# A change to a kernel

A Trainium2 kernel in raw Bass. Each change is traced through the code before it is run; then its result is given, and at the end why.

## The inputs

From the reference program:

~~~python
kernel_name = 'mk_seq_postln_d2_jaxref_r4_c0d7a4'
~~~

The reference program's inputs, by name, type and shape:

~~~text
L0_attn_x: float32 [4, 1024, 256]
L0_attn_Wq: float32 [256, 256]
L0_attn_Wk: float32 [256, 256]
L0_attn_Wv: float32 [256, 256]
L0_attn_Wo: float32 [256, 256]
L0_attn_Wg: float32 [16, 256]
L0_attn_bg: float32 [16]
L0_ffn_router_DE: float32 [256, 8]
L0_ffn_w_in_shared_FD: float32 [512, 256]
L0_ffn_w_out_shared_DF: float32 [256, 512]
L0_ffn_w_swiglu_FD: float32 [512, 256]
L0_ffn_w_in_eDF: float32 [8, 256, 512]
L0_ffn_w_swiglu_eDF: float32 [8, 256, 512]
L0_ffn_w_out_eFD: float32 [8, 512, 256]
L1_attn_Wk: float32 [256, 256]
L1_attn_bk: float32 [256]
L1_attn_Wq: float32 [256, 256]
L1_attn_bq: float32 [256]
L1_attn_Wv: float32 [256, 256]
L1_attn_bv: float32 [256]
L1_attn_Wlr: float32 [256, 1]
L1_attn_blr: float32 [1]
L1_attn_W1: float32 [256, 256]
L1_attn_b1: float32 [256]
L1_attn_W2: float32 [256, 256]
L1_attn_b2: float32 [256]
L1_ffn_W1: float32 [1024, 256]
L1_ffn_b1: float32 [1024]
L1_ffn_W2: float32 [256, 1024]
L1_ffn_b2: float32 [256]
~~~

## The kernel

This version passes the check below. Parts that the changes do not touch are left out, as marked.

~~~python
from contextlib import ExitStack
import concourse.bass as bass
from concourse import mybir
F32 = mybir.dt.float32
F32R = mybir.dt.float32r
BF16 = mybir.dt.bfloat16
I32 = mybir.dt.int32
U32 = mybir.dt.uint32
ALU = mybir.AluOpType
ACT = mybir.ActivationFunctionType
AX = mybir.AxisListType
P = 128
B, S, D = 4, 1024, 256
NTOK = B * S
NT = NTOK // P
NC = S // P
# ... lines 17 to 19 left out
F = 512
# ... lines 21 to 29 left out
    waits = [(sem, value if isinstance(value, int) else e.to_reg(value)) for sem, value in waits]
    e.wait_ge(mem["begun"], 1)
    for sem, value in waits:
# ... lines 33 to 47 left out
def build_attention(nc, io, mem):
    X, XT, ident = mem["X"], mem["XT"], mem["ident"]
    with ExitStack() as c2:
        def sb(name, shape, dt=F32):
            return c2.enter_context(nc.sbuf_tensor("a_" + name, shape, dt))
        def sem(name):
            return c2.enter_context(nc.semaphore("a_" + name))
        def psum(name, shape):
            return c2.enter_context(nc.psum_tensor("a_" + name, shape, F32))
# ... lines 57 to 84 left out
        mv = mem["mv"]
        shift = [sb(f"shift{p}", [P, B]) for p in range(2)]
        rstd = [sb(f"rstd{p}", [P, B]) for p in range(2)]
        nt, na = sb("nt", [P, B]), sb("na", [P, B])
# ... lines 89 to 104 left out
        o_ready, res_done, bn_done, ag_done, nw = (sem(k) for k in ("o_ready", "res_done", "bn_done", "ag_done", "nw"))
        sh_done, xn_done, xnt_ready, xnt_read, r_ready, r_read = (
            sem(k) for k in ("sh_done", "xn_done", "xnt_ready", "xnt_read", "r_ready", "r_read"))
        n_done, dg_done = sem("n_done"), sem("dg_done")
        id_done = sem("id_done")
        FIRST, LAST, SP_OPS = -5, NT + 1, 14
# ... lines 111 to 123 left out
        with nc.Block() as block:
            @block.sync
            def _(sp):
# ... lines 127 to 200 left out
            def _(pe):
# ... lines 202 to 245 left out
                def turn_x(j):
                    pe.wait_ge(xn_done, j + 1)
                    pe.wait_ge(v_read, 3 * min(j + 9, NT))
                    if j >= 1:
                        pe.wait_ge(xnt_read, j)
                    for g in range(G):
                        mm = pe.transpose(bV[:, HALF + g * P:HALF + (g + 1) * P], X[:, j, g * P:(g + 1) * P], ident[:, :])
                    mm.then_inc(xnt_ready, 1)
# ... lines 254 to 387 left out
            def _(act):
# ... lines 389 to 454 left out
                def normalize(j):
                    T, b = divmod(j, 4)
                    act.wait_ge(sh_done, T + 1)
                    act.activation(X[:, j, :], X[:, j, :], ACT.Identity, bias=shift[T % 2][:, b:b + 1], scale=rstd[T % 2][:, b:b + 1]).then_inc(xn_done, 1)
                def y_out(j):
# ... lines 460 to 509 left out
            def _(v):
# ... lines 511 to 611 left out
            def _(pool):
# ... lines 613 to 651 left out
def build_shared_and_routes(nc, io, mem):
    X, XT, Win_s, Wsw_s, Wout, Wout_s = mem["X"], mem["XT"], mem["Win_s"], mem["Wsw_s"], mem["Wout"], mem["Wout_s"]
    FC, RING, NS = F // P, 6, NB - 1
    with ExitStack() as c2:
        def sb(name, shape, dt=F32):
            return c2.enter_context(nc.sbuf_tensor("r_" + name, shape, dt))
        def sem(name):
            return c2.enter_context(nc.semaphore("r_" + name))
        def bank(name):
            return c2.enter_context(nc.psum_tensor("sh_" + name, [P, 512], F32))
# ... lines 662 to 682 left out
        RB = 2
# ... lines 684 to 691 left out
        bA, bB, bO = [bank("bA0"), bank("bA1")], [bank("bB0"), bank("bB1")], [bank("bO0"), bank("bO1")]
        w_in, dve, counted, gate_ready, cuts = sem("w_in"), sem("dve"), sem("counted"), sem("gate_ready"), sem("cuts")
        mx_done = sem("mx_done")
        wr_in, nw, ls_done, ln_done, lt_ready, lt_read, lr_ready, lr_read = (
# ... lines 696 to 699 left out
        mid_ready, sw_ready, silu_done, h_done, o_ready, o_read = (
            sem(k) for k in ("mid_ready", "sw_ready", "silu_done", "h_done", "o_ready", "o_read"))
        with nc.Block() as block:
            @block.sync
            def _(sp):
# ... lines 705 to 719 left out
            def _(pe):
                def up(i):
                    q, f = divmod(i, FC)
                    wait(pe, silu_done, i - 1)
                    for g in range(G):
                        mm = pe.matmul(bA[i % 2][:, :], Win_s[:, g, f * P:(f + 1) * P], XT[:, g, q * 512:(q + 1) * 512], start=(g == 0), stop=(g == G - 1))
                    mm.then_inc(mid_ready, 1)
                    wait(pe, h_done, i - 1)
                    for g in range(G):
                        mm = pe.matmul(bB[i % 2][:, :], Wsw_s[:, g, f * P:(f + 1) * P], XT[:, g, q * 512:(q + 1) * 512], start=(g == 0), stop=(g == G - 1))
                    mm.then_inc(sw_ready, 1)
                def down(q):
                    pe.wait_ge(h_done, FC * (q + 1))
                    if q == 0:
                        pe.wait_ge(ws_in, 16)
                    for k in range(4):
                        wait(pe, o_read, 2 * (q - 1) + k // 2 + 1)
                        if q == 0:
                            pe.wait_ge(lt_read, 2)
                        for f in range(FC):
                            mm = pe.matmul(bO[k // 2][:, (k % 2) * D:(k % 2 + 1) * D], hT[:, (FC * q + f) % RING, k * P:(k + 1) * P], Wout_s[:, f, :],
                                           start=(f == 0), stop=(f == FC - 1))
                        if k % 2 == 1:
                            mm.then_inc(o_ready, 1)
# ... lines 744 to 775 left out
            def _(act):
# ... lines 777 to 804 left out
            def _(v):
# ... lines 806 to 817 left out
                def residual(q):
                    v.wait_ge(row_ready, 8 * (q + 1))
                    for k in range(2):
                        v.wait_ge(o_ready, 2 * q + k + 1)
                        xk = X[:, 4 * q + 2 * k:4 * q + 2 * k + 2, :].rearrange("p t d -> p (t d)")
# ... lines 823 to 902 left out
            def _(pool):
# ... lines 904 to 909 left out
                mv, y = mem["mv"][(NC - 1) % 2], late_r[:, :]
# ... lines 911 to 929 left out
def build_expert_tiles(nc, mem, name_, count, shared, before={}, each={}, after={}):
    X, ident, Win, Wsw, Wout = mem["X"], mem["ident"], mem["Win"], mem["Wsw"], mem["Wout"]
    with ExitStack() as c2:
        def sb(name, shape, dt=F32):
            return c2.enter_context(nc.sbuf_tensor(name_ + name, shape, dt))
        def sem(name):
            return c2.enter_context(nc.semaphore(name_ + name))
        def bank(name):
            return c2.enter_context(nc.psum_tensor(name_ + name, [P, 512], F32))
# ... lines 939 to 944 left out
        bX, bA, bB, bH, bO = bank("bX"), bank("bA"), bank("bB"), bank("bH"), bank("bO")
        x_in, y_out = mem["x_in"], mem["y_out"]
        xt_ready, xt_read, mid_ready, sw_ready, silu_done, h_done, ht_ready, ht_read, o_ready, o_read = (
# ... lines 948 to 952 left out
        with nc.Block() as block:
            @block.sync
            def _(sp):
# ... lines 956 to 970 left out
            def _(pe):
# ... lines 972 to 1022 left out
            def _(act):
                if "act" in before:
                    before["act"](act)
                def body(n, m, turn):
# ... lines 1027 to 1034 left out
                    if has_(n, 2) and not shared:
# ... lines 1036 to 1038 left out
                        act.activation(yo[m % 2][:, :], bO[:, 0:D], ACT.Copy).then_inc(o_read, 1)
                run(act, body)
            @block.vector
            def _(v):
                if "v" in before:
                    before["v"](v)
                def body(n, m, turn):
                    if has_(n, 2):
                        v.wait_ge(ht_ready, n - 1)
                        wait(v, o_ready, n - 2)
                        v.tensor_copy(hT[:, :], bH[:, :]).then_inc(ht_read, 1)
# ... lines 1050 to 1056 left out
                    if has_(n, 2) and shared:
                        v.wait_ge(o_ready, n - 1)
                        xj = X[:, bass.ds(n - 2, 1), :].rearrange("p o d -> p (o d)")
                        v.tensor_tensor(xj, bO[:, 0:D], xj, ALU.add).then_inc(o_read, 1)
# ... lines 1061 to 1064 left out
            def _(pool):
# ... lines 1066 to 1069 left out
NB = NTOK // 512
# ... lines 1071 to 1075 left out
def build_memory(nc, io, mem):
    X, XT, ident, slot = mem["X"], mem["XT"], mem["ident"], mem["slot"]
    with ExitStack() as c2:
        def sb(name, shape, dt=F32):
            return c2.enter_context(nc.sbuf_tensor("m_" + name, shape, dt))
        def sem(name):
            return c2.enter_context(nc.semaphore("m_" + name))
        def bank(name):
            return c2.enter_context(nc.psum_tensor("m_" + name, [P, 512], F32))
# ... lines 1085 to 1089 left out
        bias = sb("bias", [P, 4, G])
# ... lines 1091 to 1093 left out
        stat, mv = sb("stat", [P, 4, 6]), sb("mv", [P, 4, 2])
        nt, na = sb("nt", [P, 4]), sb("na", [P, 4])
        rstd = [sb(f"rstd{p}", [P, 4]) for p in range(2)]
        shift = [sb(f"shift{p}", [P, 4]) for p in range(2)]
# ... lines 1098 to 1117 left out
        add1, add2, bn_done, ag_done, nw, sh_done = (sem(k) for k in ("add1", "add2", "bn_done", "ag_done", "nw", "sh_done"))
# ... lines 1119 to 1139 left out
        with nc.Block() as block:
            @block.sync
            def _(sp):
                for dst, name in ((Wk, "m_Wk"), (Wv, "m_Wv"), (W1, "m_W1")):
                    sp.dma_start(dst[:, :, :], io[name].rearrange("(g p) n -> p g n", p=P)).then_inc(w_in, 16)
                sp.dma_start(bias[:, :, :], io["m_bias"]).then_inc(w_in, 16)
# ... lines 1146 to 1165 left out
            def _(pe):
                def tokens(q):
                    return lambda i: XT[:, i, q * 512:(q + 1) * 512]
                def turn_x(q):
                    if q >= 2:
                        pe.wait_ge(td1_read, 2 * (q - 1))
                    b = pair(q - 1, TX)
                    for k in range(4):
                        pe.wait_ge(xn_done, 4 * q + k + 1)
                        for g in range(G):
                            mm = pe.transpose(b[g][:, k * P:(k + 1) * P], X[:, 4 * q + k, g * P:(g + 1) * P], ident[:, :])
                    mm.then_inc(tx_ready, 1)
# ... lines 1178 to 1195 left out
                def first(q):
                    pe.wait_ge(k_read, 2 * (q + 1))
                    pe.wait_ge(lr_read, q + 1)
                    plane(pe, pair(q - 1, Z1), W1, lambda i: h0[:, i, :]).then_inc(z1_ready, 1)
                def second(q):
                    if q >= 1:
                        pe.wait_ge(td2_read, 2 * q)
                    pe.wait_ge(h1_done, 2 * (q + 1))
                    plane(pe, pair(q, Z2), W2, lambda i: h1[:, i, :]).then_inc(z2_ready, 1)
# ... lines 1205 to 1301 left out
                pe.wait_ge(th0_read, 2 * NB)
                queries(0, pair(q, KEY))
                pe.wait_ge(td1_read, 2 * (NB - 1))
# ... lines 1305 to 1307 left out
                pe.wait_ge(th1_read, 2 * NB)
# ... lines 1309 to 1313 left out
                pe.wait_ge(td2_read, 2 * NB)
# ... lines 1315 to 1318 left out
            def _(act):
                def normalize(q):
                    act.wait_ge(sh_done, q + 1)
                    for k in range(4):
                        act.activation(X[:, 4 * q + k, :], X[:, 4 * q + k, :], ACT.Identity, bias=shift[q % 2][:, k:k + 1],
                                       scale=rstd[q % 2][:, k:k + 1]).then_inc(xn_done, 1)
# ... lines 1325 to 1328 left out
                def keys(q):
# ... lines 1330 to 1332 left out
                    for g in range(G):
                        act.activation(h0[:, g, :], pair(q - 1, KEY)[g][:, :], ACT.Identity, bias=bias[:, 0, g:g + 1]).then_inc(k_read, 1)
                def targets(q):
# ... lines 1336 to 1338 left out
                    for g in range(G):
                        act.activation(vb[:, g, :], pair(q - 1, VAL)[g][:, :], ACT.Identity, bias=bias[:, 1, g:g + 1]).then_inc(v_read, 1)
                def rates(q):
# ... lines 1342 to 1344 left out
                    act.activation(al4[:, :], pair(q - 1, LR)[0][:, 0:P], ACT.Sigmoid, bias=blr[:, 0:1]).then_inc(lr_read, 1)
                def first(q):
                    act.wait_ge(z1_ready, q + 1)
                    if q >= 1:
                        act.wait_ge(dv1_done, 2 * q)
                    for g in range(G):
                        act.activation(s1[:, g, :], pair(q - 1, Z1)[g][:, :], ACT.Sigmoid, bias=bias[:, 2, g:g + 1]).then_inc(s1_done, 1)
                def second(q):
                    act.wait_ge(z2_ready, q + 1)
                    if q >= 1:
                        act.wait_ge(dv2_done, 2 * q)
                    for g in range(G):
                        act.activation(s2[:, g, :], pair(q, Z2)[g][:, :], ACT.Sigmoid, bias=bias[:, 3, g:g + 1]).then_inc(s2_done, 1)
# ... lines 1358 to 1372 left out
                def queries(j, b):
                    act.wait_ge(q_ready, j + 1)
                    for g in range(G):
                        act.activation(XT[:, g, j * 512:(j + 1) * 512], b[g][:, :], ACT.Identity, bias=bq[:, g:g + 1]).then_inc(q_read, 1)
# ... lines 1377 to 1391 left out
                for q in range(NB - 1):
# ... lines 1393 to 1404 left out
                    if q == TERN:
                        act.wait_ge(gam_done, 2)
                        for k in range(2):
                            act.activation(raw[k], raw[k], ACT.Identity, bias=magic[:, 0:1], scale=gam[:, k:k + 1]).then_inc(tern, 1)
# ... lines 1409 to 1421 left out
            def _(v):
                def combine(q):
                    p, turn = q % 2, q // 2 + 1
                    x4 = X[:, 4 * q:4 * q + 4, :].rearrange("p t d -> p (t d)")
# ... lines 1426 to 1433 left out
                    for k in range(4):
                        v.bn_stats(stat[:, k, :], X[:, 4 * q + k, :]).then_inc(bn_done, 1)
                    v.wait_ge(bn_done, 4 * (q + 1))
                    if q >= 1:
                        v.wait_ge(sh_done, q)
                    for k in range(4):
                        v.bn_aggr(mv[:, k, :], stat[:, k, :]).then_inc(ag_done, 1)
                def scales(q):
                    v.wait_ge(ag_done, 4 * (q + 1))
                    if q >= 2:
                        v.wait_ge(xn_done, 4 * (q - 1))
                    rsqrt_group(v, nw, 12 * q, mv[:, :, 1], nt[:, :], na[:, :], rstd[q % 2][:, :])
                    v.wait_ge(nw, 12 * (q + 1))
                    v.scalar_tensor_tensor(out=shift[q % 2][:, :], in0=mv[:, :, 0], scalar=-1.0, in1=rstd[q % 2][:, :],
                                           op0=ALU.mult, op1=ALU.mult).then_inc(sh_done, 1)
                def first(q):
                    b = pair(q - 1, Z1)
                    for g in range(G):
# ... lines 1452 to 1454 left out
                        v.scalar_tensor_tensor(out=sl1[:, g, :], in0=b[g][:, :], scalar=bias[:, 2, g:g + 1], in1=s1[:, g, :],
# ... lines 1456 to 1468 left out
                    for g in range(G):
                        v.wait_ge(w1_done, 2 * q + g + 1)
                        v.tensor_tensor(dv1[:, g, :], s1[:, g, :], dv1[:, g, :], ALU.subtract).then_inc(dv1_done, 1)
                    v.wait_ge(v_read, 2 * (q + 1))
                    v.wait_ge(h1_done, 2 * (q + 1))
                    for g in range(G):
                        v.tensor_tensor(u[:, g, :], h1[:, g, :], vb[:, g, :], ALU.subtract).then_inc(u0_done, 1)
                def second(q):
                    b = pair(q, Z2)
                    for g in range(G):
# ... lines 1479 to 1481 left out
                        v.scalar_tensor_tensor(out=sl2[:, g, :], in0=b[g][:, :], scalar=bias[:, 3, g:g + 1], in1=s2[:, g, :],
# ... lines 1483 to 1496 left out
                    for g in range(G):
                        v.wait_ge(w2_done, 2 * q + g + 1)
                        v.tensor_tensor(dv2[:, g, :], s2[:, g, :], dv2[:, g, :], ALU.subtract).then_inc(dv2_done, 1)
# ... lines 1500 to 1530 left out
                def sum_weights():
                    v.wait_ge(tern_in, 32)
                    for k in range(2):
                        v.tensor_reduce(sums[:, k:k + 1], raw[k], AX.X, ALU.add, apply_absolute_value=True).then_inc(sums_done, 1)
# ... lines 1535 to 1551 left out
                scales(0)
                for k in range(2):
                    v.wait_ge(eo_ready, k + 1)
                    xk = X[:, 4 * (NB - 1) + 2 * k:4 * (NB - 1) + 2 * k + 2, :].rearrange("p t d -> p (t d)")
                    v.tensor_tensor(xk, ring[1][k][:, :], xk, ALU.add).then_inc(eo_read, 1)
                combine(1)
                scales(1)
                first(0)
                for q in range(NB):
                    second(q)
                    if q + 2 < NB:
                        combine(q + 2)
                        scales(q + 2)
# ... lines 1565 to 1569 left out
                    if q + 1 < NB:
                        first(q + 1)
# ... lines 1572 to 1586 left out
                v.wait_ge(bsum_done, NB)
                adamw(mem["bn"][:, :, :].rearrange("p k g -> p (k g)"), bias[:, 2:4, :].rearrange("p k g -> p (k g)"), bsum[:, :])
                v.wait_ge(g2_ready, NB)
                adamw(mem["W2n"][:, :, :].rearrange("p g d -> p (g d)"), W2[:, :, :].rearrange("p g d -> p (g d)"), gW[1][:, :])
                v.wait_ge(g1_ready, NB)
# ... lines 1592 to 1594 left out
            def _(pool):
# ... lines 1596 to 1598 left out
                    for k in range(2):
                        for t in range(4):
                            pool.indirect_dma_start(out=got[q % 2][k][:, t, :], out_offset=None, in_=mem["outs"],
                                                    in_offset=bass.IndirectOffsetOnAxis(ap=slot[:, k, 4 * q + t:4 * q + t + 1], axis=0)).then_inc(came[q % 2][k], 16)
                for p in range(2):
                    pool.wait_ge(mem["y_out"][p], 16 * len(range(p, NI, 2)))
                for q in range(NB):
                    fetch(q)
# ... lines 1607 to 1613 stand in the diff
        def sem(name):
            return c2.enter_context(nc.semaphore("q_" + name))
        def bank(name):
            return c2.enter_context(nc.psum_tensor("q_" + name, [P, 512], F32))
        Wq, bq = sb("Wq", [P, G, D]), sb("bq", [P, G])
# ... lines 1619 to 1625 stand in the diff
        rstd, shift = [sb(f"rstd{p}", [P, 8]) for p in range(2)], [sb(f"shift{p}", [P, 8]) for p in range(2)]
        RA, RB, bH, bO = ([bank(f"{k}0"), bank(f"{k}1")] for k in ("RA", "RB", "bH", "bO"))
        wq_in, b_in = sem("wq_in"), sem("b_in")
        q_ready, q_read, z1_ready, s1_done, sl1_done, h1_done = (sem(k) for k in ("q_ready", "q_read", "z1_ready", "s1_done", "sl1_done", "h1_done"))
        z2_ready, s2_done, sl2_done, h2_done, th_ready, res_done = (sem(k) for k in ("z2_ready", "s2_done", "sl2_done", "h2_done", "th_ready", "res_done"))
        tx_ready, hi_done, lo_done, u_ready, h_read, hl_done = (sem(k) for k in ("tx_ready", "hi_done", "lo_done", "u_ready", "h_read", "hl_done"))
# ... lines 1632 to 1639 stand in the diff
                sp.dma_start(Wq[:, :, :], io["m_Wq"].rearrange("(g p) n -> p g n", p=P)).then_inc(wq_in, 16)
                sp.dma_start(bq[:, :], io["m_bq"]).then_inc(wq_in, 16)
                sp.dma_start(b1[:, :], io["t_b1"]).then_inc(b_in, 16)
                sp.dma_start(b2[:, :], io["t_b2"].rearrange("(o n) -> o n", o=1).to_broadcast([P, D])).then_inc(b_in, 16)
# ... lines 1644 to 1653 stand in the diff
                def first(q):
                    if q >= AHEAD:
                        pe.wait_ge(q_read, 2 * (q + 1 - AHEAD))
                    if q >= 2:
                        pe.wait_ge(lo_done, 2 * (q - 1))
                    plane(pe, RA, W1n, lambda i: XT[:, i, q * 512:(q + 1) * 512]).then_inc(z1_ready, 1)
                def second(q):
                    if q >= 1:
                        pe.wait_ge(res_done, 2 * q)
                    pe.wait_ge(h1_done, 2 * (q + 1))
                    plane(pe, RB, W2n, lambda i: h1[:, i, :]).then_inc(z2_ready, 1)
                def queries(q, b):
                    if q == AHEAD:
                        pe.wait_ge(wq_in, 32)
                    plane(pe, b, Wq, lambda i: XT[:, i, q * 512:(q + 1) * 512]).then_inc(q_ready, 1)
                def turn_h(q):
                    pe.wait_ge(h2_done, 2 * (q + 1))
                    for k in range(4):
                        for g in range(G):
                            mm = pe.transpose(RB[k // 2][:, (k % 2) * D + g * P:(k % 2) * D + (g + 1) * P], h2[:, g, k * P:(k + 1) * P], ident[:, :])
                        if k % 2 == 1:
                            mm.then_inc(th_ready, 1)
                def turn_x(q):
                    if q + 1 < NB:
                        pe.wait_ge(sl1_done, 2 * (q + 2))
                    else:
                        pe.wait_ge(lo_done, 2 * q)
                    for k in range(4):
                        pe.wait_ge(xn_done, 4 * q + k + 1)
                        for g in range(G):
                            mm = pe.transpose(RA[g][:, k * P:(k + 1) * P], X[:, 4 * q + k, g * P:(g + 1) * P], ident[:, :])
                    mm.then_inc(tx_ready, 1)
                def up(q, f):
                    if f == 0:
                        pe.wait_ge(hi_done, 2 * (q + 1))
                        pe.wait_ge(lo_done, 2 * (q + 1))
# ... lines 1690 to 1700 stand in the diff
                    pe.wait_ge(hl_done, FC * q + f + 1)
                    if f == 0 and q >= 1:
# ... lines 1703 to 1714 stand in the diff
                        queries(5, bH)
                    if q == 1:
                        pe.wait_ge(q_read, 2)
                        queries(7, bH)
                    if block_of(q - 3):
                        down(q - 3, 6)
                        down(q - 3, 7)
                    if block_of(t):
                        up(t, 0)
                        up(t, 1)
                        up(t, 2)
                        up(t, 3)
                        down(t, 0)
                        down(t, 1)
                    if block_of(q - 1):
                        turn_x(q - 1)
                    if block_of(q):
                        second(q)
                    if q == 0:
                        queries(6, bO)
                    if block_of(t):
                        down(t, 2)
# ... lines 1737 to 1749 stand in the diff
                    act.wait_ge(z1_ready, q + 1)
                    if q >= 1:
                        act.wait_ge(sl1_done, 2 * q)
                    for g in range(G):
                        act.activation(s1[:, g, :], RA[g][:, :], ACT.Sigmoid, bias=bn[:, 0, g:g + 1]).then_inc(s1_done, 1)
                def second(q):
                    act.wait_ge(z2_ready, q + 1)
                    if q >= 1:
                        act.wait_ge(sl2_done, 2 * q)
                    for g in range(G):
                        act.activation(s2[:, g, :], RB[g][:, :], ACT.Sigmoid, bias=bn[:, 1, g:g + 1]).then_inc(s2_done, 1)
                def queries(q, n, b):
                    act.wait_ge(q_ready, n + 1)
                    for g in range(G):
                        act.activation(XT[:, g, q * 512:(q + 1) * 512], b[g][:, :], ACT.Identity, bias=bq[:, g:g + 1]).then_inc(q_read, 1)
                def x_hi(q):
                    act.wait_ge(tx_ready, q + 1)
                    for g in range(G):
                        act.activation(xr[q % 2][:, 0, g, :], RA[g][:, :], ACT.Copy).then_inc(hi_done, 1)
                def hidden(q, f):
                    n = FC * q + f
# ... lines 1771 to 1778 stand in the diff
                        act.activation(X[:, 4 * q + k, :], X[:, 4 * q + k, :], ACT.Identity, bias=shift[q % 2][:, k:k + 1],
                                       scale=rstd[q % 2][:, k:k + 1]).then_inc(xn_done, 1)
                def finish(q, lo, hi):
                    act.wait_ge(sh_done, q + 4)
                    p = (q + 3) % 2
# ... lines 1784 to 1790 stand in the diff
                    if q == 0:
                        act.wait_ge(wq_in, 32)
                        queries(5, 0, bH)
                    if block_of(q - 4):
                        finish(q - 4, 0, 2)
                    if block_of(t):
                        if t == 0:
# ... lines 1798 to 1813 stand in the diff
                    if block_of(t):
                        for f in range(4, FC):
# ... lines 1816 to 1821 stand in the diff
                    if q >= 1:
                        v.wait_ge(h1_done, 2 * q)
                    for g in range(G):
                        v.wait_ge(s1_done, 2 * q + g + 1)
                        v.scalar_tensor_tensor(out=sl[:, g, :], in0=RA[g][:, :], scalar=bn[:, 0, g:g + 1], in1=s1[:, g, :],
                                               op0=ALU.add, op1=ALU.mult).then_inc(sl1_done, 1)
                    if q >= 1:
                        v.wait_ge(h2_done, 2 * q)
                        v.wait_ge(z2_ready, q)
                    if q >= AHEAD:
                        v.wait_ge(q_read, 2 * (q + 1 - AHEAD))
                    for g in range(G):
                        v.wait_ge(sl1_done, 2 * q + g + 1)
                        v.tensor_tensor(h1[:, g, :], XT[:, g, q * 512:(q + 1) * 512], sl[:, g, :], ALU.add).then_inc(h1_done, 1)
                def second(q):
                    for g in range(G):
                        v.wait_ge(s2_done, 2 * q + g + 1)
                        v.scalar_tensor_tensor(out=sm[:, g, :], in0=RB[g][:, :], scalar=bn[:, 1, g:g + 1], in1=s2[:, g, :],
                                               op0=ALU.add, op1=ALU.mult).then_inc(sl2_done, 1)
                    if q >= 1:
                        v.wait_ge(th_ready, 2 * q)
                    for g in range(G):
                        v.wait_ge(sl2_done, 2 * q + g + 1)
                        v.tensor_tensor(h2[:, g, :], h1[:, g, :], sm[:, g, :], ALU.add).then_inc(h2_done, 1)
                def residual(q):
                    for k in range(2):
                        v.wait_ge(th_ready, 2 * q + k + 1)
                        xk = X[:, 4 * q + 2 * k:4 * q + 2 * k + 2, :].rearrange("p o d -> p (o d)")
                        v.tensor_tensor(xk, RB[k][:, :], xk, ALU.add).then_inc(res_done, 1)
                def add_out(q):
                    for k in range(2):
                        v.wait_ge(o_ready, 2 * q + k + 1)
                        v.wait_ge(b_done, q + 1)
                        xk = X[:, 4 * q + 2 * k:4 * q + 2 * k + 2, :].rearrange("p o d -> p (o d)")
                        v.tensor_tensor(xk, bO[k][:, :], xk, ALU.add).then_inc(out_done, 1)
                def add_b2(q):
# ... lines 1858 to 1860 left out
                    v.tensor_tensor(X[:, 4 * q:4 * q + 4, :], X[:, 4 * q:4 * q + 4, :], b2[:, :].unsqueeze(1).to_broadcast([P, 4, D]),
                                    ALU.add).then_inc(b_done, 1)
                def x_lo(q):
                    for g in range(G):
                        v.wait_ge(hi_done, 2 * q + g + 1)
                        v.tensor_tensor(xr[q % 2][:, 1, g, :], RA[g][:, :], xr[q % 2][:, 0, g, :], ALU.subtract).then_inc(lo_done, 1)
                def stats(q, base, src, bn_done, ag_done):
# ... lines 1868 to 1870 left out
                    for k in range(4):
                        v.bn_stats(stat[:, base + k, :], X[:, 4 * q + k, :]).then_inc(bn_done, 1)
                    v.wait_ge(bn_done, 4 * (q + 1))
                def gather_stats(q, base, ag_done):
                    for k in range(4):
                        v.bn_aggr(mv[:, base + k, :], stat[:, base + k, :]).then_inc(ag_done, 1)
                def scales(q):
                    lo = 0 if block_of(q) else 4
                    hi = 8 if block_of(q - 3) else 4
                    r, d = rstd[q % 2][:, lo:hi], shift[q % 2][:, lo:hi]
                    if block_of(q):
                        v.wait_ge(ag1_done, 4 * (q + 1))
                    if block_of(q - 3):
                        v.wait_ge(ag2_done, 4 * (q - 2))
                    if block_of(q - 2):
                        v.wait_ge(xn_done, 4 * (q - 1))
                    if block_of(q - 5):
                        v.wait_ge(yn_done, 4 * (q - 4))
                    rsqrt_group(v, nw, 12 * q, mv[:, lo:hi, 1], nt[:, lo:hi], na[:, lo:hi], r)
# ... lines 1890 to 1898 stand in the diff
                        v.wait_ge(sh_done, q)
# ... lines 1900 to 1922 stand in the diff
    def link(ins):
        nonlocal step
        step += 1
        ins.then_inc(sem, 1)
        if step < 12:
            v.wait_ge(sem, base + step)
    link(v.tensor_scalar(t, var, EPS, None, ALU.add))
    link(v.tensor_scalar(a.bitcast(I32), t.bitcast(I32), 1, None, ALU.arith_shift_right))
    link(v.tensor_scalar(y.bitcast(I32), a.bitcast(I32), -1.0, float(0x5F3759DF), ALU.mult, ALU.add))
    for _ in range(3):
        link(v.tensor_tensor(a, y, y, ALU.mult))
        link(v.scalar_tensor_tensor(out=a, in0=a, scalar=-0.5, in1=t, op0=ALU.mult, op1=ALU.mult))
        link(v.scalar_tensor_tensor(out=y, in0=a, scalar=1.5, in1=y, op0=ALU.add, op1=ALU.mult))
# ... lines 1936 to 1942 left out
def build(nc, io, out):
    with ExitStack() as ctx:
        def sb(name, shape, dt=F32):
            return ctx.enter_context(nc.sbuf_tensor(name, shape, dt))
        mem = {
            "X": sb("X", [P, NT, D]),
# ... lines 1949 to 1958 left out
            "ad": nc.dram_tensor("ad", (NB, 4, P), F32, kind="Internal").ap(),
            "ed": nc.dram_tensor("ed", (NC, B, 32, P), F32, kind="Internal").ap(),
        }
        mem["mv"] = [sb(f"mv{p}", [P, B, 2]) for p in range(2)]
        mem["yo"], mem["xg"] = ([mem["XT"][:, g, p * D:(p + 1) * D] for p in range(2)] for g in range(G))
        mem["x_in"], mem["y_out"] = ([ctx.enter_context(nc.semaphore(f"{k}{p}")) for p in range(2)] for k in ("x_in", "y_out"))
# ... lines 1965 to 1969 left out
        mem["Wout_s"] = shared.enter_context(nc.sbuf_tensor("Wout_s", [P, 4, D], F32))
        experts = ctx.enter_context(ExitStack())
        mem["Win"] = experts.enter_context(nc.sbuf_tensor("Win", [P, E8, G, F], F32))
        mem["Wsw"] = experts.enter_context(nc.sbuf_tensor("Wsw", [P, E8, G, F], F32))
        mem["Wout"] = experts.enter_context(nc.sbuf_tensor("Wout", [P, E8, 4, D], F32))
# ... lines 1975 to 1977 left out
        mem["ternary"] = sb("W1r", [P, G, 4 * D], F32R), sb("W2r", [P, 4 * D // P, D], F32R)
        mem["W1n"], mem["W2n"], mem["bn"] = sb("W1n", [P, G, D]), sb("W2n", [P, G, D]), sb("bn", [P, 2, G])
        build_memory(nc, io, mem)
        build_read_and_mlp(nc, io, mem, out)
def kernel(**inputs):
# ... lines 1983 to 1996 left out
    arrays = {
# ... lines 1998 to 2008 left out
        "m_bias": np.stack([columns(a[f"L1_attn_{k}"]) for k in ("bk", "bv", "b1", "b2")], axis=1),
# ... lines 2010 to 2028 left out
~~~

## The check

Each version is built for the chip and then run in the instruction-level simulator with its race detector on. The run must end, and the outputs must be finite and agree with the reference within bounds. A version can fail by a data race, a semaphore race, a deadlock, NaN or inf, wrong values, a read of memory that it has not written, or a refusal by the build. The simulator fills memory that was never written with NaN and refuses most reads of bytes that still belong to an earlier tile. The race detector takes semaphore waits and drains, with what follows from them, as order. Queue order serves between TensorE's matmuls and transposes, except in the row-tile case below; on another engine it does not order a compute instruction's write after an earlier compute instruction's read, whatever the distance. It also counts as data races, when nothing orders them, two engines on one PSUM bank and 32-partition quadrant, reads included; two matmuls from different row tiles of one tiling mode into one bank and quadrant; and two Pool instructions in which different Q7 cores both read or both write the same 16 partitions, the cores being counted from each operand's start partition. A wait on an engine's compute instruction covers its earlier compute instructions. Most reads of SBUF or PSUM bytes last written under another tensor's name are refused, padding included.

## Change 1, to the kernel above

~~~diff
--- before.py
+++ after.py
@@ -1607,7 +1607,7 @@
 def build_read_and_mlp(nc, io, mem, out):
     X, XT, ident, W1n, W2n, bn = mem["X"], mem["XT"], mem["ident"], mem["W1n"], mem["W2n"], mem["bn"]
     W1r, W2r = mem["ternary"]
-    FC, AHEAD = 4 * D // P, 5
+    FC, AHEAD, LAST = 4 * D // P, 5, NB - 1
     with ExitStack() as c2:
         def sb(name, shape, dt=F32):
             return c2.enter_context(nc.sbuf_tensor("q_" + name, shape, dt))
@@ -1619,7 +1619,7 @@
         b1, b2 = sb("b1", [P, FC]), sb("b2", [P, D])
         h1, h2, s1, s2, sl, sm = (sb(k, [P, G, 512]) for k in ("h1", "h2", "s1", "s2", "sl", "sm"))
         xr = [sb(f"xr{p}", [P, 2, G, 512], F32R) for p in range(2)]
-        hr = sb("hr", [P, 2, 4, 512], F32R)
+        hr = sb("hr", [P, 2, 8, 512], F32R)
         hf = [sb(f"hf{k}", [P, 512]) for k in range(2)]
         stat, mv = sb("stat", [P, 8, 6]), sb("mv", [P, 8, 2])
         nt, na = sb("nt", [P, 8]), sb("na", [P, 8])
@@ -1632,8 +1632,12 @@
         o_ready, b_done, out_done = sem("o_ready"), sem("b_done"), sem("out_done")
         bn1_done, ag1_done, bn2_done, ag2_done, nw, sh_done, xn_done, yn_done, y_out = (
             sem(k) for k in ("bn1_done", "ag1_done", "bn2_done", "ag2_done", "nw", "sh_done", "xn_done", "yn_done", "y_out"))
+        fin = [[sem(f"fin_{k}{h}") for k in ("bn", "ag", "nw", "sh", "yn")] for h in range(2)]
+        fin_last = sem("fin_last")
         def block_of(q):
             return 0 <= q < NB
+        def hidden_bank(q, f):
+            return (bH + RB)[f % 4] if q >= NB - 2 else bH[f % 2]
         with nc.Block() as block:
             @block.sync
             def _(sp):
@@ -1644,10 +1648,12 @@
                 for q in range(NB - 1):
                     sp.wait_ge(yn_done, 4 * (q + 1))
                     sp.dma_start(out[:, q * P:(q + 1) * P, :].rearrange("b p d -> p b d"), X[:, 4 * q:4 * q + 4, :]).then_inc(y_out, 16)
-                q = NB - 1
                 for k in range(4):
-                    sp.wait_ge(yn_done, 4 * q + k + 1)
-                    sp.dma_start(out[k, q * P:(q + 1) * P, :], X[:, 4 * q + k, :]).then_inc(y_out, 16)
+                    if k < 3:
+                        sp.wait_ge(fin[k // 2][4], k % 2 + 1)
+                    else:
+                        sp.wait_ge(fin_last, 1)
+                    sp.dma_start(out[k, LAST * P:NB * P, :], X[:, 4 * LAST + k, :]).then_inc(y_out, 16)
                 sp.wait_ge(y_out, 16 * (NB - 1 + 4))
             @block.tensor
             def _(pe):
@@ -1690,11 +1696,15 @@
                         if q == 0:
                             pe.wait_ge(q_read, 2 * (NB - AHEAD))
                     n = FC * q + f
-                    if n >= 2:
+                    if q == NB - 2 and f == 2:
+                        pe.wait_ge(res_done, 2 * NB)
+                    if q >= NB - 2 and n >= FC * (NB - 2) + 2:
+                        pe.wait_ge(h_read, n - 3)
+                    elif n >= 2:
                         pe.wait_ge(h_read, n - 1)
                     for g in range(G):
                         for part in range(2):
-                            mm = pe.matmul(bH[f % 2][:, :], W1r[:, g, f * P:(f + 1) * P], xr[q % 2][:, part, g, :],
+                            mm = pe.matmul(hidden_bank(q, f)[:, :], W1r[:, g, f * P:(f + 1) * P], xr[q % 2][:, part, g, :],
                                            start=(g == 0 and part == 0), stop=(g == G - 1 and part == 1))
                     mm.then_inc(u_ready, 1)
                 def down(q, f):
@@ -1703,12 +1713,70 @@
                         pe.wait_ge(out_done, 2 * q)
                     for k in range(4):
                         for part in range(2):
-                            mm = pe.matmul(bO[k // 2][:, (k % 2) * D:(k % 2 + 1) * D], hr[:, part, f % 4, k * P:(k + 1) * P], W2r[:, f, :],
+                            mm = pe.matmul(bO[k // 2][:, (k % 2) * D:(k % 2 + 1) * D], hr[:, part, f, k * P:(k + 1) * P], W2r[:, f, :],
                                            start=(f == 0 and part == 0 and k % 2 == 0), stop=(f == FC - 1 and part == 1), skip_group_check=True)
                         if f == FC - 1 and k % 2 == 1:
                             mm.then_inc(o_ready, 1)
-                for q in range(NB + 3):
+                def down_half(q, f, h):
+                    if h == 0:
+                        pe.wait_ge(hl_done, FC * q + f + 1)
+                    if f == 0:
+                        pe.wait_ge(out_done, 2 * (q - 1) + h + 1)
+                    for k in range(2):
+                        for part in range(2):
+                            mm = pe.matmul(bO[h][:, k * D:(k + 1) * D], hr[:, part, f, (2 * h + k) * P:(2 * h + k + 1) * P], W2r[:, f, :],
+                                           start=(f == 0 and part == 0 and k == 0), stop=(f == FC - 1 and part == 1), skip_group_check=True)
+                    if f == FC - 1:
+                        mm.then_inc(o_ready, 1)
+                def third():
+                    first(2)
+                    turn_h(1)
+                    for f in range(4):
+                        up(0, f)
+                    down(0, 0)
+                    second(2)
+                    down(0, 1)
+                    turn_x(1)
+                    down(0, 2)
+                    up(0, 4)
+                    down(0, 3)
+                    up(0, 5)
+                    turn_h(2)
+                    down(0, 4)
+                    up(0, 6)
+                    down(0, 5)
+                    up(0, 7)
+                def drain():
+                    t = NB - 2
+                    up(t, 0)
+                    down(t - 1, 6)
+                    up(t, 1)
+                    down(t - 1, 7)
+                    up(t, 2)
+                    up(t, 3)
+                    down(t, 0)
+                    turn_x(LAST)
+                    for f in range(1, 5):
+                        down(t, f)
+                        up(t, f + 3)
+                    down(t, 5)
+                    up(LAST, 0)
+                    up(LAST, 1)
+                    down(t, 6)
+                    up(LAST, 2)
+                    down(t, 7)
+                    up(LAST, 3)
+                    for f in range(FC):
+                        down_half(LAST, f, 0)
+                        if f + 4 < FC:
+                            up(LAST, f + 4)
+                    for f in range(FC):
+                        down_half(LAST, f, 1)
+                for q in range(NB):
                     t = q - 2
+                    if q == 2:
+                        third()
+                        continue
                     if block_of(q):
                         first(q)
                     if q == 0:
@@ -1737,13 +1805,14 @@
                         up(t, 4)
                         down(t, 3)
                         up(t, 5)
-                    if block_of(q):
+                    if q != 1:
                         turn_h(q)
                     if block_of(t):
                         down(t, 4)
                         up(t, 6)
                         down(t, 5)
                         up(t, 7)
+                drain()
             @block.scalar
             def _(act):
                 def first(q):
@@ -1771,8 +1840,8 @@
                     act.wait_ge(u_ready, n + 1)
                     if n >= 2:
                         act.wait_ge(hl_done, n - 1)
-                    act.activation(hf[f % 2][:, :], bH[f % 2][:, :], ACT.Relu, bias=b1[:, f:f + 1])
-                    act.activation(hr[:, 0, f % 4, :], bH[f % 2][:, :], ACT.Relu, bias=b1[:, f:f + 1]).then_inc(h_read, 1)
+                    act.activation(hf[f % 2][:, :], hidden_bank(q, f)[:, :], ACT.Relu, bias=b1[:, f:f + 1])
+                    act.activation(hr[:, 0, f, :], hidden_bank(q, f)[:, :], ACT.Relu, bias=b1[:, f:f + 1]).then_inc(h_read, 1)
                 def normalize(q):
                     act.wait_ge(sh_done, q + 1)
                     for k in range(4):
@@ -1784,7 +1853,13 @@
                     for k in range(lo, hi):
                         act.activation(X[:, 4 * q + k, :], X[:, 4 * q + k, :], ACT.Identity, bias=shift[p][:, 4 + k:5 + k],
                                        scale=rstd[p][:, 4 + k:5 + k]).then_inc(yn_done, 1)
-                for q in range(NB + 4):
+                def finish_last(h):
+                    rs, sh = rstd[h][:, 4:6], shift[h][:, 4:6]
+                    act.wait_ge(fin[h][3], 1)
+                    for k in range(2 - h):
+                        act.activation(X[:, 4 * LAST + 2 * h + k, :], X[:, 4 * LAST + 2 * h + k, :], ACT.Identity, bias=sh[:, k:k + 1],
+                                       scale=rs[:, k:k + 1]).then_inc(fin[h][4], 1)
+                for q in range(NB + 3):
                     t = q - 2
                     if block_of(q):
                         first(q)
@@ -1798,16 +1873,19 @@
                             act.wait_ge(b_in, 32)
                         hidden(t, 0)
                         hidden(t, 1)
-                    if block_of(q - 1):
+                    if block_of(q - 1) and q != 2:
                         normalize(q - 1)
                     if q == 1:
                         queries(7, 2, bH)
                     if block_of(t):
                         hidden(t, 2)
                         hidden(t, 3)
+                    if q == 2:
+                        normalize(1)
+                        second(2)
                     if block_of(q - 1):
                         x_hi(q - 1)
-                    if block_of(q):
+                    if block_of(q) and q != 2:
                         second(q)
                     if q == 0:
                         queries(6, 1, bO)
@@ -1816,6 +1894,8 @@
                             hidden(t, f)
                     if block_of(q - 4):
                         finish(q - 4, 2, 4)
+                for h in range(2):
+                    finish_last(h)
             @block.vector
             def _(v):
                 def first(q):
@@ -1890,9 +1970,36 @@
                     v.wait_ge(nw, 12 * (q + 1))
                     v.scalar_tensor_tensor(out=d, in0=mv[:, lo:hi, 0], scalar=-1.0, in1=r,
                                            op0=ALU.mult, op1=ALU.mult).then_inc(sh_done, 1)
-                for q in range(NB + 3):
+                def last_half(h):
+                    bn_d, ag_d, nw_d, sh_d, _ = fin[h]
+                    lo = 4 + 2 * h
+                    r, d, x0 = rstd[h][:, 4:6], shift[h][:, 4:6], 4 * LAST + 2 * h
+                    xk = X[:, x0:x0 + 2, :].rearrange("p o d -> p (o d)")
+                    v.wait_ge(o_ready, 2 * LAST + h + 1)
+                    v.wait_ge(b_done, NB)
+                    v.tensor_tensor(xk, bO[h][:, :], xk, ALU.add).then_inc(out_done, 1)
+                    v.wait_ge(out_done, 2 * LAST + h + 1)
+                    v.wait_ge(ag2_done, 4 * LAST)
+                    for k in range(2):
+                        v.bn_stats(stat[:, lo + k, :], X[:, x0 + k, :]).then_inc(bn_d, 1)
+                    v.wait_ge(bn_d, 2)
+                    v.wait_ge(sh_done, NB + 2)
+                    for k in range(2):
+                        v.bn_aggr(mv[:, lo + k, :], stat[:, lo + k, :]).then_inc(ag_d, 1)
+                    v.wait_ge(ag_d, 2)
+                    v.wait_ge(yn_done, 4 * LAST)
+                    rsqrt_group(v, nw_d, 0, mv[:, lo:lo + 2, 1], nt[:, lo:lo + 2], na[:, lo:lo + 2], r)
+                    v.wait_ge(nw_d, 12)
+                    v.scalar_tensor_tensor(out=d, in0=mv[:, lo:lo + 2, 0], scalar=-1.0, in1=r,
+                                           op0=ALU.mult, op1=ALU.mult).then_inc(sh_d, 1)
+                    if h == 1:
+                        v.wait_ge(sh_d, 1)
+                        v.tensor_scalar(X[:, x0 + 1, :], X[:, x0 + 1, :], r[:, 1:2], d[:, 1:2], ALU.mult, ALU.add).then_inc(fin_last, 1)
+                for q in range(NB + 2):
                     if block_of(q):
                         first(q)
+                    if q == 2:
+                        scales(1)
                     if block_of(q - 3):
                         add_out(q - 3)
                         stats(q - 3, 4, out_done, bn2_done, ag2_done)
@@ -1900,23 +2007,27 @@
                         gather_stats(q - 3, 4, ag2_done)
                     if block_of(q - 2):
                         add_b2(q - 2)
-                    if block_of(q - 1):
+                    if block_of(q - 1) and q != 2:
                         x_lo(q - 1)
                     if block_of(q):
                         second(q)
+                        if q == 2:
+                            x_lo(1)
                         residual(q)
                         stats(q, 0, res_done, bn1_done, ag1_done)
                         if q >= 1:
                             v.wait_ge(sh_done, q)
                         gather_stats(q, 0, ag1_done)
-                    if block_of(q) or block_of(q - 3):
+                    if q != 1:
                         scales(q)
+                for h in range(2):
+                    last_half(h)
             @block.gpsimd
             def _(pool):
                 for q in range(NB):
                     for f in range(FC):
                         pool.wait_ge(h_read, FC * q + f + 1)
-                        pool.tensor_tensor(hr[:, 1, f % 4, :], hf[f % 2][:, :], hr[:, 0, f % 4, :], ALU.subtract).then_inc(hl_done, 1)
+                        pool.tensor_tensor(hr[:, 1, f, :], hf[f % 2][:, :], hr[:, 0, f, :], ALU.subtract).then_inc(hl_done, 1)
                 pool.wait_ge(hl_done, FC * NB)
 def rsqrt_group(v, sem, base, var, t, a, y):
     step = 0
~~~

### Trace

1. Hunks in order.
- Header: `LAST` = 7 (NB = 8, FC = 8, AHEAD = 5).
- Buffers: `hr` becomes `[P, 2, 8, 512]` and is indexed by `f`.
- Names: 11 semaphores (`fin` twice five, `fin_last`) and `hidden_bank`, which spreads blocks 6 and 7 over bH0, bH1, RB0, RB1.
- sync: the last four stores wait on `fin[..][4]` and `fin_last`.
- tensor: new waits in `up`; new `down_half`, `third`, `drain`; `turn_h(1)` moves into `third`.
- scalar: `hidden` uses the new banks; `normalize(1)` and `second(2)` are reordered; `finish_last` is added.
- vector: `scales(1)` moves to trip 2 and `x_lo(1)` after `second(2)`; `last_half` is added; the loop ends at q = 9.
- gpsimd: `hr` index.

2. Space and names. `hr` grows by 16 KiB per partition to 32 KiB. Visible live tensors: X 32, XT presumably 32, Wout_s 4, ternary weights 16, W1n/W2n 4, Wq and b2 3, six h/s planes 24, xr 16, hr 32, hf 4, about 167 KiB. The unshown lines hold the rest and the release of the expert weights, so no exact total can be formed; the visible sum sits well under about 208 KiB. This function's semaphores go from 32 to 43, against the 256 on the core, of which some are reserved.

3. Does `hr[:, 0, f]` get overwritten before `down(q-1, f)` has read it? `hidden(q, f)` waits `u_ready` from `up(q, f)`, so `up(q, f)` must follow `down(q-1, f)` on TensorE, where the Trainium skill's PSUM page says matmuls start and complete in program order. In the loop, `down(q - 3, 6)` and `7` precede `up(t, 0)`. In `drain`, `up(6,0)` precedes `down(5,6)`, but slot 0 was read by `down(5,0)` on trip 7. `up(7,0..3)` follow `down(6,0..5)`; `up(7,4..7)` follow `down(6,7)`. Pool's write of part 1 comes after `h_read`, hence after the same point. Every slot is free.

4. The hidden banks. n = 48 (bH0) waits `h_read` 47, covering n = 46; n = 49 waits 48, covering n = 47. n = 50 goes to RB0: does it hit `residual(7)`? `pe.wait_ge(res_done, 2 * NB)` = 16 covers both RB banks, and n = 51 follows on the queue. n = 52 waits 49, covering n = 48; n = 54 waits 51, covering n = 50; n = 62 waits 59, covering n = 58. The four-deep distance matches `n - 3` throughout, with readers on ScalarE only.

5. `third` and trips 1 and 2, checked for a cycle. Vector trip 1 ends in `residual(1)`, needing `th_ready` 4. TensorE issues `first(2)` (lo_done 2, given by `x_lo(0)` earlier in that trip), then `turn_h(1)` (h2_done 4, from `second(1)`, also earlier). So `residual(1)` proceeds.
ScalarE trip 2: `first(2)`, hidden 0 to 3, `normalize(1)`. The last needs `sh_done` 2, from `scales(1)` after Vector's `first(2)`, which needs only `s1_done`. TensorE `second(2)` needs `res_done` 4 and `h1_done` 6, then feeds ScalarE `second(2)`. `turn_x(1)` needs `sl1_done` 6 and `xn_done` 8; then `x_hi(1)`, `x_lo(1)`. Vector runs `second(2)`, `x_lo(1)`, then `residual(2)` awaiting `turn_h(2)`. Before that transpose TensorE runs `up(0,5)` (h_read 4) and `down(0,3)` (hl_done 4), both from hidden 0 to 3. No cycle.

6. Data in that reorder. RA: `turn_x(1)` overwrites Z1 of block 2 after `sl1_done` 6, which implies `s1_done`; `first(3)` waits `lo_done` 4. RB: `second(2)` waits for `residual(1)`; `turn_h(1)` waits for h2, after both Z2 readers. Stats: `gather_stats(1)` waits `sh_done` 1; `gather_stats(2)` waits 2, satisfied because `scales(1)` precedes it. Hidden 7 of block 0 and `down(0,6)`, `down(0,7)` remain for trip 3. Whatever `add_b2` waits for in its unshown lines, its order is unchanged: `add_b2(1)` on trip 3 still follows `x_lo(1)`.

7. The tail for a deadlock. `up(6,2)` awaits `residual(7)`, fed by `turn_h(7)` on trip 7, already issued. ScalarE trip 8: `finish(4)` needs `sh_done` 8 from `scales(7)`; then hidden(6,0..1), `normalize(7)`, hidden(6,2..3), `x_hi(7)`. TensorE `down(6,0)` needs `out_done` 12 from `add_out(5)`, fed by `down(5,7)` just before. `turn_x(7)` needs `lo_done` 14 and `xn_done` 32, both reachable. `down(6,1..3)` use hidden work ahead of `x_hi(7)`; `down(6,4)` uses work after it. `up(7,0)` needs `lo_done` 16 from `x_lo(7)` on Vector trip 8. `scales(9)` needs `yn_done` 20, from `finish(4)`. `finish(6)` waits `sh_done` 10, and the count is scales 0 to 9, ten. All waits advance.

8. `down_half`. Half 0 waits `out_done` 13 before bO0, half 1 waits 14 before bO1, matching `add_out(6)`. `o_ready` is 14 after block 6, then 15 and 16; `last_half` asks for 15 and 16. Half 1 skips `hl_done` because half 0 already waited for all eight. The start matmul at k = 0 clears the bank's bits, so k = 1 first overwrites its columns: both halves accumulate properly. Vector reads bO0 while TensorE writes bO1, separate banks.

9. `last_half` small buffers. `stat[4:8]` was last read by `gather_stats(6)`: `ag2_done` 28 closes it. `mv` was read by `scales(9)`: `sh_done` 10. `rstd[0][4:6]` and `rstd[1][4:6]` were read by `finish(5)` and `finish(6)`: `yn_done` 28. `nt` and `na` are covered by the earlier `nw` waits. Both passes have their own `nw_d` from base 0 and reach 12. The bn, aggr and shift steps each wait for their producers, so the same-engine read hazard in the Trainium skill's VectorE page does not arise.

10. Last outputs. `finish_last(0)` normalizes two tiles, `finish_last(1)` one (`range(2 - h)`); Vector does tile 3 with `r[:, 1:2]`, `d[:, 1:2]` after `sh_d` 1. mult then add equals scale plus shift; the scalars are fp32 `[P, 1]` and legal. The stores wait 1, 2, 1 and `fin_last` 1. `y_out` totals 7 + 4 DMAs, as waited. Each new semaphore has one incrementing engine.

11. Weighing. No fault appears on the printed lines. The riskiest new access is matmul n = 50 writing RB0 while Vector may still be reading it; `pe.wait_ge(res_done, 2 * NB)` closes it. Residual doubt is the unshown space and `add_b2` lines. The forecast is a pass.

Verdict before the run: it passes the check (chance of passing: 88 in 100).

### Result

The version passed the check. It also gave the right result on a Trainium2 chip.

## Why change 1 passed

A near version failed with a semaphore race:

~~~text
SemaphoreRace: SP (I-9987) waits for semaphore $105 q_fin_yn1 >= 1, which can be met by DVE (I-12445) (incremented it to 1) and also by Activation (I-11630) (incremented it to 2): on hardware the wait may pass after either.
~~~

From that version to this one:

~~~diff
--- before.py
+++ after.py
@@ -1634,4 +1634,5 @@
             sem(k) for k in ("bn1_done", "ag1_done", "bn2_done", "ag2_done", "nw", "sh_done", "xn_done", "yn_done", "y_out"))
         fin = [[sem(f"fin_{k}{h}") for k in ("bn", "ag", "nw", "sh", "yn")] for h in range(2)]
+        fin_last = sem("fin_last")
         def block_of(q):
             return 0 <= q < NB
@@ -1649,5 +1650,8 @@
                     sp.dma_start(out[:, q * P:(q + 1) * P, :].rearrange("b p d -> p b d"), X[:, 4 * q:4 * q + 4, :]).then_inc(y_out, 16)
                 for k in range(4):
-                    sp.wait_ge(fin[k // 2][4], k % 2 + 1)
+                    if k < 3:
+                        sp.wait_ge(fin[k // 2][4], k % 2 + 1)
+                    else:
+                        sp.wait_ge(fin_last, 1)
                     sp.dma_start(out[k, LAST * P:NB * P, :], X[:, 4 * LAST + k, :]).then_inc(y_out, 16)
                 sp.wait_ge(y_out, 16 * (NB - 1 + 4))
@@ -1968,9 +1972,10 @@
                                            op0=ALU.mult, op1=ALU.mult).then_inc(sh_done, 1)
                 def last_half(h):
-                    bn_d, ag_d, nw_d, sh_d, yn_d = fin[h]
+                    bn_d, ag_d, nw_d, sh_d, _ = fin[h]
                     lo = 4 + 2 * h
                     r, d, x0 = rstd[h][:, 4:6], shift[h][:, 4:6], 4 * LAST + 2 * h
                     xk = X[:, x0:x0 + 2, :].rearrange("p o d -> p (o d)")
                     v.wait_ge(o_ready, 2 * LAST + h + 1)
+                    v.wait_ge(b_done, NB)
                     v.tensor_tensor(xk, bO[h][:, :], xk, ALU.add).then_inc(out_done, 1)
                     v.wait_ge(out_done, 2 * LAST + h + 1)
@@ -1990,5 +1995,5 @@
                     if h == 1:
                         v.wait_ge(sh_d, 1)
-                        v.tensor_scalar(X[:, x0 + 1, :], X[:, x0 + 1, :], r[:, 1:2], d[:, 1:2], ALU.mult, ALU.add).then_inc(yn_d, 1)
+                        v.tensor_scalar(X[:, x0 + 1, :], X[:, x0 + 1, :], r[:, 1:2], d[:, 1:2], ALU.mult, ALU.add).then_inc(fin_last, 1)
                 for q in range(NB + 2):
                     if block_of(q):
~~~

The easiest place to break is the final normalize, which two engines share. `finish_last(1)` runs `range(2 - h)`, one trip, so ScalarE writes tile 2 and increments `fin[1][4]`. The vector engine writes tile 3 with its `tensor_scalar`.

In the near version that `tensor_scalar` also incremented `fin[1][4]`, through `yn_d`. SP's wait for tile 2 (k = 2) is `fin[k // 2][4] >= k % 2 + 1`, so `fin[1][4] >= 1`. The message names this wait: SP I-9987 on `q_fin_yn1 >= 1`, which DVE I-12445 or Activation I-11630 could meet. If the vector engine came first, tile 2 could be stored before ScalarE had normalized it. That consequence on a chip is not run.

Here `.then_inc(fin_last, 1)` and `sp.wait_ge(fin_last, 1)` take the vector engine off that semaphore. ScalarE alone now increments `fin[0][4]`, to 2, and `fin[1][4]`, to 1, and the vector engine alone increments `fin_last`. Each store's wait thus names its own producer. The finding that either of two increments can meet this wait is the message's.

The spread banks hold too: `pe.wait_ge(res_done, 2 * NB)` keeps matmul n = 50 off RB0 until `residual(7)` has read it. This version passed the check and was right on a chip.

The trace in hindsight. Step 10 decided it: "Each new semaphore has one incrementing engine", with stores waiting 1, 2, 1 and `fin_last` 1.

Step 5, false: "which needs only `s1_done`". Vector's `first(2)` also waits `h1_done` 4, `h2_done` 4, `z2_ready` 2 and `sl1_done` 5 and 6; all can be met, so no cycle follows.

Step 5, false: "Vector trip 1 ends in `residual(1)`". `stats(1)` and `gather_stats(1)` follow it.

Step 6, false: "Hidden 7 of block 0" remaining for trip 3. ScalarE runs `range(4, FC)` at q = 2, so it is in trip 2; only `down(0,6)` and `down(0,7)` remain.

Step 2's space total and step 6's `add_b2` rested on left-out lines. The result settles both doubts for this version.

To carry over. When a change splits the last tiles between two engines, list who increments each semaphore that a store waits on, and give each engine its own if a partial count releases a store and the other engine's increment is ordered neither after that store's wait nor after the increments it counts.
